# Gate (GRU) stage: the edge-count transpose, its PSUM evacuation and the reciprocal move behind the group loops

A Trainium2 kernel in raw Bass, reviewed for correctness before it was run.

## The reference

~~~python
import numpy as np
import jax
import jax.numpy as jnp
def _softmax(x, axis=-1):
    return jax.nn.softmax(x, axis=axis)
def _gelu(x):
    return jax.nn.gelu(x, approximate=True)
def _silu(x):
    return jax.nn.silu(x)
def _sigmoid(x):
    return jax.nn.sigmoid(x)
def _layernorm(x, axis=-1, eps=1e-05):
    m = jnp.mean(x, axis=axis, keepdims=True)
    v = jnp.var(x, axis=axis, keepdims=True)
    return (x - m) / jnp.sqrt(v + eps)
def _scatter_add(tgt, idx, src, axis=0):
    return tgt.at[idx].add(src)
def _segment_sum(src, seg, n):
    return jax.ops.segment_sum(src, seg, n)
kernel_name = 'mk_gnn_preln_d4_gnn_r8_bd3655'
def setup_inputs(seed: int=0):
    np.random.seed(seed)
    _w = jnp.asarray
    def _rec_inputs():
        import jax
        import jax.numpy as jnp
        _gk = jax.random.key(seed)
        x = -0.000202 + 1 * jax.random.normal(jax.random.fold_in(_gk, 1), (12500, 64), jnp.float32)
        _s = jax.random.randint(jax.random.fold_in(_gk, 2), (100000,), 0, 12500, jnp.int32)
        _d = jax.random.randint(jax.random.fold_in(_gk, 3), (100000,), 0, 12500, jnp.int32)
        _loop = jnp.arange(12500, dtype=jnp.int32)
        src = jnp.concatenate([_s, _d, _loop])
        dst = jnp.concatenate([_d, _s, _loop])
        _o = jnp.argsort(dst, stable=True)
        src = src[_o]
        dst = dst[_o]
        edge_attr_32 = 0.000102155 + 1.00015 * jax.random.normal(jax.random.fold_in(_gk, 12), (212500, 32), jnp.float32)
        edge_type_200 = jax.random.randint(jax.random.fold_in(_gk, 14), (212500,), 0, 200, jnp.int32)
        return (x, src, dst, edge_attr_32, edge_type_200)
    x, src, dst, edge_attr_32, edge_type_200 = _rec_inputs()
    def _L0_gnn_setup():
        import jax, jax.numpy as jnp
        import numpy as np
        N_ENT = 12500
        N_REL = 200
        D = 64
        E = 150000
        def _edge_norm(edge_index, num_ent):
            row, col = (edge_index[0], edge_index[1])
            ones = jnp.ones(row.shape[0], dtype=jnp.float32)
            deg = jax.ops.segment_sum(ones, row, num_segments=num_ent)
            deg_inv = jnp.where(deg > 0, jax.lax.rsqrt(jnp.maximum(deg, 1.0)), 0.0)
            return deg_inv[row] * deg_inv[col]
        key = jax.random.key(seed)
        k1, k2, k3, k4, k5 = jax.random.split(key, 5)
        x = jax.random.normal(k1, (N_ENT, D), dtype=jnp.float32)
        r = jax.random.normal(k2, (N_REL, D), dtype=jnp.float32)
        W = jax.random.normal(k3, (D, D), dtype=jnp.float32) * (1.0 / np.sqrt(D))
        edge_index = jax.random.randint(k4, (2, E), 0, N_ENT, dtype=jnp.int64)
        edge_type = jax.random.randint(k5, (E,), 0, N_REL, dtype=jnp.int64)
        return {'x': x, 'r': r, 'W': W, 'edge_index': edge_index, 'edge_type': edge_type}
    _L0_gnn_all = _L0_gnn_setup()
    _L0_gnn_in = {k: v for k, v in _L0_gnn_all.items() if k in ('r', 'W')}
    del _L0_gnn_all
    def _L1_gnn_setup():
        import jax, jax.numpy as jnp
        import numpy as np
        N_NODES = 12500
        N_EDGES = 125000
        NODE_DIM = 64
        EDGE_DIM = 32
        HIDDEN = 64
        def _unif(key, shape, fan_in):
            bound = 1.0 / np.sqrt(fan_in)
            return jax.random.uniform(key, shape, jnp.float32, -bound, bound)
        key = jax.random.key(seed)
        ks = jax.random.split(key, 11)
        node_features = jax.random.normal(ks[0], (N_NODES, NODE_DIM), jnp.float32)
        edge_index = jax.random.randint(ks[1], (2, N_EDGES), 0, N_NODES, dtype=jnp.int64)
        edge_features = jax.random.normal(ks[2], (N_EDGES, EDGE_DIM), jnp.float32)
        in_dim = 2 * NODE_DIM + EDGE_DIM
        W1 = _unif(ks[3], (HIDDEN, in_dim), in_dim)
        b1 = _unif(ks[4], (HIDDEN,), in_dim)
        W2 = _unif(ks[5], (HIDDEN, HIDDEN), HIDDEN)
        b2 = _unif(ks[6], (HIDDEN,), HIDDEN)
        w_ih = _unif(ks[7], (3 * NODE_DIM, HIDDEN), NODE_DIM)
        w_hh = _unif(ks[8], (3 * NODE_DIM, NODE_DIM), NODE_DIM)
        b_ih = _unif(ks[9], (3 * NODE_DIM,), NODE_DIM)
        b_hh = _unif(ks[10], (3 * NODE_DIM,), NODE_DIM)
        return {'node_features': node_features, 'edge_index': edge_index, 'edge_features': edge_features, 'W1': W1, 'b1': b1, 'W2': W2, 'b2': b2, 'w_ih': w_ih, 'w_hh': w_hh, 'b_ih': b_ih, 'b_hh': b_hh}
    _L1_gnn_all = _L1_gnn_setup()
    _L1_gnn_in = {k: v for k, v in _L1_gnn_all.items() if k in ('W1', 'b1', 'W2', 'b2', 'w_ih', 'w_hh', 'b_ih', 'b_hh')}
    del _L1_gnn_all
    def _L2_gnn_setup():
        import jax, jax.numpy as jnp
        import numpy as np
        N_NODES = 12500
        N_EDGES = 200000
        D = 64
        H = 128
        key = jax.random.key(seed)
        k = jax.random.split(key, 8)
        feat = jax.random.normal(k[0], (N_NODES, D), dtype=jnp.float32)
        edge_src = jax.random.randint(k[1], (N_EDGES,), 0, N_NODES, dtype=jnp.int32)
        edge_dst = jax.random.randint(k[2], (N_EDGES,), 0, N_NODES, dtype=jnp.int32)
        W1 = jax.random.normal(k[3], (D, H), dtype=jnp.float32) * (1.0 / np.sqrt(D))
        b1 = jnp.zeros((H,), dtype=jnp.float32)
        W2 = jax.random.normal(k[4], (H, D), dtype=jnp.float32) * (1.0 / np.sqrt(H))
        b2 = jnp.zeros((D,), dtype=jnp.float32)
        eps = jnp.zeros((1,), dtype=jnp.float32)
        return {'feat': feat, 'edge_src': edge_src, 'edge_dst': edge_dst, 'W1': W1, 'b1': b1, 'W2': W2, 'b2': b2, 'eps': eps}
    _L2_gnn_all = _L2_gnn_setup()
    _L2_gnn_in = {k: v for k, v in _L2_gnn_all.items() if k in ('W1', 'b1', 'W2', 'b2', 'eps')}
    del _L2_gnn_all
    def _L3_gnn_setup():
        import jax, jax.numpy as jnp
        import numpy as np
        N_NODES = 12500
        key = jax.random.key(seed)
        k1, k2, k3, k4, k5 = jax.random.split(key, 5)
        x = jax.random.normal(k1, (N_NODES, 64), dtype=jnp.float32)
        edge_index = jax.random.randint(k2, (2, 200000), 0, N_NODES, dtype=jnp.int32)
        W_l = jax.random.normal(k3, (64, 64), dtype=jnp.float32) * 0.1
        b_l = jax.random.normal(k4, (64,), dtype=jnp.float32) * 0.1
        W_r = jax.random.normal(k5, (64, 64), dtype=jnp.float32) * 0.1
        return {'x': x, 'edge_index': edge_index, 'W_l': W_l, 'b_l': b_l, 'W_r': W_r}
    _L3_gnn_all = _L3_gnn_setup()
    _L3_gnn_in = {k: v for k, v in _L3_gnn_all.items() if k in ('W_l', 'b_l', 'W_r')}
    del _L3_gnn_all
    return {'x': x, 'src': src, 'dst': dst, 'edge_attr_32': edge_attr_32, 'edge_type_200': edge_type_200, 'L0_gnn_r': _L0_gnn_in['r'], 'L0_gnn_W': _L0_gnn_in['W'], 'L1_gnn_W1': _L1_gnn_in['W1'], 'L1_gnn_b1': _L1_gnn_in['b1'], 'L1_gnn_W2': _L1_gnn_in['W2'], 'L1_gnn_b2': _L1_gnn_in['b2'], 'L1_gnn_w_ih': _L1_gnn_in['w_ih'], 'L1_gnn_w_hh': _L1_gnn_in['w_hh'], 'L1_gnn_b_ih': _L1_gnn_in['b_ih'], 'L1_gnn_b_hh': _L1_gnn_in['b_hh'], 'L2_gnn_W1': _L2_gnn_in['W1'], 'L2_gnn_b1': _L2_gnn_in['b1'], 'L2_gnn_W2': _L2_gnn_in['W2'], 'L2_gnn_b2': _L2_gnn_in['b2'], 'L2_gnn_eps': _L2_gnn_in['eps'], 'L3_gnn_W_l': _L3_gnn_in['W_l'], 'L3_gnn_b_l': _L3_gnn_in['b_l'], 'L3_gnn_W_r': _L3_gnn_in['W_r']}
def reference(x, src, dst, edge_attr_32, edge_type_200, L0_gnn_r, L0_gnn_W, L1_gnn_W1, L1_gnn_b1, L1_gnn_W2, L1_gnn_b2, L1_gnn_w_ih, L1_gnn_w_hh, L1_gnn_b_ih, L1_gnn_b_hh, L2_gnn_W1, L2_gnn_b1, L2_gnn_W2, L2_gnn_b2, L2_gnn_eps, L3_gnn_W_l, L3_gnn_b_l, L3_gnn_W_r):
    import jax
    import jax.numpy as jnp
    def _L0_gnn_ref(x, r, W, edge_index, edge_type):
        import jax, jax.numpy as jnp
        import numpy as np
        N_ENT = 12500
        N_REL = 200
        D = 64
        E = 150000
        def _edge_norm(edge_index, num_ent):
            row, col = (edge_index[0], edge_index[1])
            ones = jnp.ones(row.shape[0], dtype=jnp.float32)
            deg = jax.ops.segment_sum(ones, row, num_segments=num_ent)
            deg_inv = jnp.where(deg > 0, jax.lax.rsqrt(jnp.maximum(deg, 1.0)), 0.0)
            return deg_inv[row] * deg_inv[col]
        h_j = x[edge_index[1]]
        h_r = r[edge_type]
        composed = h_j
        msg = composed @ W
        norm = _edge_norm(edge_index, N_ENT)
        msg = msg * norm[:, None]
        out = jax.ops.segment_sum(msg, edge_index[0], num_segments=N_ENT)
        return out
    def _L1_gnn_ref(node_features, edge_index, edge_features, W1, b1, W2, b2, w_ih, w_hh, b_ih, b_hh):
        import jax, jax.numpy as jnp
        import numpy as np
        N_NODES = 12500
        N_EDGES = 125000
        NODE_DIM = 64
        EDGE_DIM = 32
        HIDDEN = 64
        def _unif(key, shape, fan_in):
            bound = 1.0 / np.sqrt(fan_in)
            return jax.random.uniform(key, shape, jnp.float32, -bound, bound)
        src, dst = (edge_index[0], edge_index[1])
        x = jnp.concatenate([node_features[src], node_features[dst], edge_features], axis=-1)
        h = jax.nn.relu(x @ W1.T + b1)
        messages = h @ W2.T + b2
        agg = jax.ops.segment_sum(messages, dst, num_segments=node_features.shape[0])
        gi = agg @ w_ih.T + b_ih
        gh = node_features @ w_hh.T + b_hh
        i_r, i_z, i_n = jnp.split(gi, 3, axis=-1)
        h_r, h_z, h_n = jnp.split(gh, 3, axis=-1)
        r = jax.nn.sigmoid(i_r + h_r)
        z = jax.nn.sigmoid(i_z + h_z)
        n = jnp.tanh(i_n + r * h_n)
        return (1.0 - z) * n + z * node_features
    def _L2_gnn_ref(feat, edge_src, edge_dst, W1, b1, W2, b2, eps):
        import jax, jax.numpy as jnp
        import numpy as np
        N_NODES = 12500
        N_EDGES = 200000
        D = 64
        H = 128
        neigh = jax.ops.segment_sum(feat[edge_src], edge_dst, num_segments=N_NODES)
        h = (1.0 + eps[0]) * feat + neigh
        h = jnp.maximum(h @ W1 + b1, 0.0) @ W2 + b2
        return h
    def _L3_gnn_ref(x, edge_index, W_l, b_l, W_r):
        import jax, jax.numpy as jnp
        import numpy as np
        N_NODES = 12500
        src = edge_index[0]
        dst = edge_index[1]
        msg = x[src]
        agg = jax.ops.segment_sum(msg, dst, num_segments=N_NODES)
        cnt = jax.ops.segment_sum(jnp.ones_like(dst, dtype=x.dtype), dst, num_segments=N_NODES)
        mean = agg / jnp.maximum(cnt, 1.0)[:, None]
        out = mean @ W_l.T + b_l + x @ W_r.T
        return jax.nn.relu(out)
    edge_index = jnp.stack([src, dst])
    h = jnp.maximum(_layernorm(x, axis=-1), 0.0)
    x = x + _L0_gnn_ref(h, L0_gnn_r, L0_gnn_W, edge_index, edge_type_200)
    h = jnp.maximum(_layernorm(x, axis=-1), 0.0)
    x = x + _L1_gnn_ref(h, edge_index, edge_attr_32, L1_gnn_W1, L1_gnn_b1, L1_gnn_W2, L1_gnn_b2, L1_gnn_w_ih, L1_gnn_w_hh, L1_gnn_b_ih, L1_gnn_b_hh)
    h = jnp.maximum(_layernorm(x, axis=-1), 0.0)
    x = x + _L2_gnn_ref(h, src, dst, L2_gnn_W1, L2_gnn_b1, L2_gnn_W2, L2_gnn_b2, L2_gnn_eps)
    h = jnp.maximum(_layernorm(x, axis=-1), 0.0)
    x = x + _L3_gnn_ref(h, edge_index, L3_gnn_W_l, L3_gnn_b_l, L3_gnn_W_r)
    return x
_drawn_inputs = setup_inputs
def setup_inputs(seed=0):
    import zlib
    import numpy as np
    out = dict(_drawn_inputs(seed))
    spreads = {'L2_gnn_b1': (0.0, 0.616), 'L2_gnn_b2': (0.0, 0.425)}
    factors = {'L1_gnn_b_hh': 3.662, 'L3_gnn_b_l': 2.973}
    for name, (base, spread) in spreads.items():
        noise = np.random.default_rng([zlib.crc32(name.encode()), seed]).standard_normal(out[name].shape)
        drawn = base * np.exp(spread * noise) if base else spread * noise
        out[name] = jnp.asarray(drawn.astype(out[name].dtype))
    for name, factor in factors.items():
        out[name] = (out[name] * factor).astype(out[name].dtype)
    return out
~~~

## The kernel before

This version failed with a data race:

~~~text
PsumBankConflict: PSUM bank conflict (core 0): Activation READ(ps_ht5) and the earlier PE WRITE(ps_ht5) both use PSUM bank 6, partitions 0-31, and nothing orders them: the earlier instruction is PE instruction #17451 and engine Activation is only synchronized with PE instructions through #17442. Two engines may not access one 2048-byte PSUM bank within the same 32-partition quadrant at the same time, reads included and whether or not their bytes overlap (here partitions 0-127 on PE and 0-127 on Activation): the bank is one single-ported RAM per partition and the hardware does not arbitrate. On trn2 the NEFF runs to completion and NRT reports TRAINIUM_NC_ERROR_TYPE_PSUM_COLLISION (NRT_EXEC_COMPLETED_WITH_ERR, code 1004), a colliding read can return corrupted data and a colliding Activation or DVE write is mostly dropped; measured for every pairing of a PE write, an Activation read or write and a DVE read or write in one block, clean across quadrants and across banks. Order the two with a semaphore wait, or put them on different banks. (neuron-cc's scheduler fences such pairs, in a pass concourse does not run; Tile serializes the accesses to each PSUM bank.)
[cut]
~~~

Parts that the change does not touch are left out, as marked.

~~~python
from contextlib import ExitStack
import concourse.bass as bass
from concourse import mybir
ALU = mybir.AluOpType
ACT = mybir.ActivationFunctionType
AX_X = mybir.AxisListType.X
F32 = mybir.dt.float32
BF16 = mybir.dt.bfloat16
I32 = mybir.dt.int32
P = 128
N_NODES = 12500
N_EDGES = 212500
F = 64
EDGE_F = 32
HID = 128
J = 104
NP = J * P
JG = 4
GN = JG * P
GROUPS = J // JG
CHUNKS = 4
JC = J // CHUNKS
K = 8
ST = K * P
SUPERS = -(-N_EDGES // ST)
SUPERS += SUPERS % 2
HALF = SUPERS // 2
TILES = SUPERS * K
EP = TILES * P
PAD_NODE = N_NODES
PARTS = 4
PACK = P
BASE_MAX = NP - P
EPS = 1e-5
RING = 4
TURNS = SUPERS // RING
LANDED = 16 * K
# ... lines 38 to 46 left out
def gnn_kernel(nc, x_in, src_steps, src_cols, dst_cols, edge_t, w0bd, w1ab, w1c, w2x, wihx, whx,
               w21, b21, w22, b22, eps_in, wl3, wr3b, out):
    with ExitStack() as ctx:
        def sb(c, name, shape, dt=F32):
            return c.enter_context(nc.sbuf_tensor(name, shape, dt))
        def psum(c, name, shape, dt=F32):
            return c.enter_context(nc.psum_tensor(name, shape, dt))
        def lasting_sem(name):
            return ctx.enter_context(nc.semaphore(name))
        stage_sems = []
        def sem(name):
            stage_sems.append(nc.alloc_semaphore(name=name))
# ... lines 59 to 63 left out
        u_tab = nc.dram_tensor("u_tab", [NP, F], F32).ap()
        a_tab = nc.dram_tensor("a_tab", [NP, F], F32).ap()
        b_tab = nc.dram_tensor("b_tab", [NP, F], F32).ap()
        h2_tab = nc.dram_tensor("h2_tab", [NP, F], F32).ap()
        h3_tab = nc.dram_tensor("h3_tab", [NP, F], F32).ap()
        parts = [nc.dram_tensor(f"part{k}", [NP + P, F], F32).ap() for k in range(PARTS)]
        cnt_tab = nc.dram_tensor("cnt_tab", [J, P], F32).ap()
# ... lines 71 to 80 left out
        dinv = sb(ctx, "dinv", [P, J])
        rcnt = sb(ctx, "rcnt", [P, J])
        base_all = sb(ctx, "base_all", [P, SUPERS + 1])
        meta = sb(ctx, "meta", [1, SUPERS], I32)
        meta_lag = sb(ctx, "meta_lag", [1, SUPERS], I32)
        cumx = sb(ctx, "cumx", [1, SUPERS], I32)
        ident = sb(ctx, "ident", [P, P])
        identb = sb(ctx, "identb", [P, P], BF16)
        iotab = sb(ctx, "iotab", [P, P], BF16)
# ... lines 90 to 113 left out
        class Norm:
# ... lines 115 to 138 left out
            def rescale(self, dve, c):
                st, cc = self.st, self.chunks[c]
                width = cc.stop - cc.start
                dve.wait_ge(rooted, self.chunks_before + c + 1)
                self.small(dve, dve.reciprocal(st[:, 1, cc], st[:, 4, cc]))
                if self.scale is not None:
                    self.small(dve, dve.tensor_tensor(st[:, 1, cc], st[:, 1, cc], self.scale[:, cc], ALU.mult))
                dve.scalar_tensor_tensor(out=h_nm[:, cc, :], in0=h_nm[:, cc, :], scalar=0.0,
                                         in1=st[:, 1, cc, None].to_broadcast([P, width, F]), op0=ALU.max,
                                         op1=ALU.mult).then_inc(normed, 1)
            def vector(self, dve):
# ... lines 150 to 169 left out
        with ExitStack() as ph:
# ... lines 171 to 199 left out
            with nc.Block() as block:
# ... lines 201 to 219 left out
                def _(act):
# ... lines 221 to 226 left out
                    act.wait_ge(w_loaded, 16 * (len(loads) + 1))
                    nc.scalar.activation(w2x_sb[0:F, F + 1:F + 2], w2x_sb[0:F, F:F + 1], ACT.Copy,
                                         scale=-1.0).then_inc(b2_negated, 1)
                    act.wait_ge(deg_ready, 1)
                    nc.scalar.activation(deg[:, 2, :], deg[:, 0, :], ACT.Sqrt).then_inc(deg_rooted, 1)
                    norm.activation(act)
                    act.wait_ge(gate_folded, 1)
                    nc.scalar.activation(wc_sb[:, :], ps_wc[0:F + 2, 0:4 * F], ACT.Copy).then_inc(gate_kept, 1)
                @block.vector
                def _(dve):
# ... lines 237 to 247 left out
                    step(dve.tensor_copy(iota_k[:, :, :], iotab[:, :, None].to_broadcast([P, P, K])))
                    step(dve.tensor_scalar(ident[:, :], iotab[:, :], pidx[:, 0:1], None, ALU.is_equal))
                    step(dve.tensor_scalar(identb[:, :], iotab[:, :], pidx[:, 0:1], None, ALU.is_equal))
                    step(dve.tensor_scalar(earlier[:, :], iotab[:, :], pidx[:, 0:1], None, ALU.is_lt))
# ... lines 252 to 271 left out
                    dve.tensor_reduce(range_p[:, 0, :], by_step, AX_X, ALU.min).then_inc(ranges_ready, 1)
                    dve.tensor_reduce(range_p[:, 1, :], by_step, AX_X, ALU.max).then_inc(ranges_ready, 1)
                    settled()
                    dve.sem_inc(codes_ready, 1)
# ... lines 276 to 286 left out
                    for c in range(2):
                        step(dve.tensor_reduce(range_c[:, c, 0:1], ps_t[0:HALF, c, :], AX_X, ALU.min))
                        step(dve.tensor_reduce(range_c[:, c, 1:2], ps_t[0:HALF, 2 + c, :], AX_X, ALU.max))
                    settled()
                    step(dve.tensor_tensor(range_c[:, :, 2], range_c[:, :, 1], range_c[:, :, 0], ALU.subtract))
# ... lines 292 to 321 left out
                    dve.wait_ge(counted, SUPERS)
                    step(dve.tensor_scalar(deg[:, 0, :], ps_deg[:, 0:J], 1.0, None, ALU.max))
                    step(dve.tensor_scalar(deg[:, 1, :], ps_deg[:, 0:J], 0.0, None, ALU.is_gt))
                    settled()
                    dve.sem_inc(deg_ready, 1)
                    dve.wait_ge(deg_rooted, 1)
                    step(dve.reciprocal(dinv[:, :], deg[:, 2, :]))
                    settled()
                    step(dve.tensor_tensor(dinv[:, :], dinv[:, :], deg[:, 1, :], ALU.mult))
# ... lines 331 to 334 left out
                def _(pe):
# ... lines 336 to 338 left out
                    for c in range(2):
                        for m in range(2):
                            last = pe.transpose(ps_t[0:HALF, 2 * m + c, :], range_p[:, m, c * HALF:(c + 1) * HALF],
                                                ident[:, :])
                    last.then_inc(ranges_turned, 1)
                    pe.matmul(ps_deg[:, 0:J], identb[:, :], zero_b[:, 0:J], start=True, stop=False,
# ... lines 345 to 355 left out
                    for c in range(2):
                        for row, column in enumerate((0, 2, 3)):
                            last = pe.matmul(ps_b[:, row, c * P:c * P + HALF],
                                             range_c[:, c, column:column + 1].to_broadcast([HALF, P]),
                                             ident[0:HALF, 0:HALF], start=True, stop=True)
                    last.then_inc(ranges_spread, 1)
                    pe.wait_ge(b2_negated, 1)
# ... lines 363 to 375 left out
        with ExitStack() as ph:
# ... lines 377 to 401 left out
            with nc.Block() as block:
# ... lines 403 to 419 left out
                def _(dve):
                    def relate(b, s):
                        need(dve, dst_spread, s - 1)
                        dve.tensor_scalar(rel[:, b, :], dstf[:, bass.ds(s * K, K)], base_all[:, bass.ds(s, 1)], -1.0,
                                          ALU.subtract, ALU.max).then_inc(rel_f, 1)
                        dve.wait_ge(rel_f, s + 1)
                        dve.tensor_scalar(relb[:, b, :], rel[:, b, :], float(P), None, ALU.min).then_inc(rel_ready, 1)
                    relate(0, 0)
                    for i in first_then_loop(dve, HALF):
                        for b in range(2):
# ... lines 430 to 457 left out
                            with dve.If(more > 0):
# ... lines 459 to 461 left out
                                with dve.Fori(0, more) as w:
                                    hold(dve, dstx_spread, seen + w + 1)
                                    dve.tensor_scalar(relx[:, :], relx[:, :], -float(P), None, ALU.add)
                                    dve.drain()
                                    dve.tensor_scalar(relxb[:, :], relx[:, :], -1.0, float(P), ALU.max,
                                                      ALU.min).then_inc(relx_ready, 1)
                                    hold(dve, msg_main, s + 1)
# ... lines 469 to 532 left out
                def _(act):
                    def copy_total(b, s, i_of):
                        act.wait_ge(tot_done, s + 1)
                        for k in range(PARTS, K):
                            hold(act, slot_done[b][k], 16 * i_of)
                        nc.scalar.activation(total[:, b, :, :], ps_tot[:, b, :, :], ACT.Copy).then_inc(tot_copied, 1)
                    for i in first_then_loop(act, HALF):
                        for b in range(2):
# ... lines 541 to 544 left out
                            hold(act, tot_done, s - 1)
                            nc.scalar.activation(msg[:, b, :, :], ps_msg[:, b, :, :], ACT.Copy).then_inc(msg_copied, 1)
                    copy_total(1, SUPERS - 1, HALF - 1)
                @block.gpsimd
# ... lines 549 to 566 left out
        with ExitStack() as ph:
# ... lines 568 to 576 left out
            HJ = J // 2
# ... lines 578 to 581 left out
            with nc.Block() as block:
# ... lines 583 to 626 left out
                def _(pe):
                    for i in first_then_loop(pe, GROUPS // 2):
                        for b in range(2):
# ... lines 630 to 632 left out
                            for q in range(2):
                                last = pe.transpose(ps_at[:, b, q, :],
                                                    agg[:, b, 2 * q:2 * q + 2, :].rearrange("p a f -> p (a f)"),
                                                    ident[:, :])
                            last.then_inc(agg_turned, 1)
                            pe.wait_ge(agg_t_ready, g + 1)
# ... lines 639 to 644 left out
                def _(act):
                    for i in first_then_loop(act, GROUPS // 2):
                        for b in range(2):
                            g = 2 * i + b
                            act.wait_ge(agg_turned, g + 1)
                            need(act, out_ready, g - 1)
                            nc.scalar.activation(agg_t[:, b, :, :], ps_at[:, b, 0:2, :], ACT.Copy).then_inc(agg_t_ready, 1)
            c3.close()
            norm = Norm(ph, 1, smalls_before=5 * CHUNKS)
            h_st = sb(ph, "h_st", [P, 2, JG, F])
            h_t = sb(ph, "h_t", [P, 2, 2, P])
            ab = sb(ph, "ab", [P, 2, 2, JG, F])
            ps_ht = psum(ph, "ps_ht", [P, 2, 4, P])
            ps_ab = psum(ph, "ps_ab", [P, 2, 2, 4 * F])
            staged, turned, turned_copied, ab_done, ab_copied = (
                sem(f"n1_{n}") for n in ("staged", "turned", "turned_copied", "ab_done", "ab_copied"))
            ab_out = [sem(f"n1_ab_out{b}") for b in range(2)]
            with nc.Block() as block:
# ... lines 663 to 682 left out
                def _(pe):
                    for i in first_then_loop(pe, GROUPS // 2):
                        for b in range(2):
# ... lines 686 to 688 left out
                            for q in range(2):
                                last = pe.transpose(ps_ht[:, b, q, :],
                                                    h_st[:, b, 2 * q:2 * q + 2, :].rearrange("p a f -> p (a f)"),
                                                    ident[:, :])
                            last.then_inc(turned, 1)
                            pe.wait_ge(turned_copied, g + 1)
# ... lines 695 to 699 left out
                def _(act):
                    norm.activation(act)
                    for i in first_then_loop(act, GROUPS // 2):
                        for b in range(2):
                            g = 2 * i + b
                            act.wait_ge(turned, g + 1)
                            need(act, ab_done, g - 1)
                            nc.scalar.activation(h_t[:, b, :, :], ps_ht[:, b, 0:2, :], ACT.Copy).then_inc(turned_copied, 1)
                @block.sync
                def _(sp):
# ... lines 710 to 736 left out
        with ExitStack() as ph:
# ... lines 738 to 762 left out
            with nc.Block() as block:
# ... lines 764 to 787 left out
                def _(dve):
# ... lines 789 to 797 left out
                    def relate(b, s):
                        need(dve, dst_spread, s - 1)
                        need(dve, hot_ready, s - 1)
                        dve.tensor_scalar(rel[:, b, :], dstf[:, bass.ds(s * K, K)], base_all[:, bass.ds(s, 1)], -1.0,
                                          ALU.subtract, ALU.max).then_inc(rel_f, 1)
                        dve.wait_ge(rel_f, s + 1)
                        dve.tensor_scalar(relb[:, b, :], rel[:, b, :], float(P), None, ALU.min).then_inc(rel_ready, 1)
# ... lines 805 to 826 left out
                    for i in first_then_loop(dve, TURNS):
                        for r in range(RING):
# ... lines 829 to 840 left out
                            with dve.If(more > 0):
# ... lines 842 to 845 left out
                                with dve.If(own_more > 0):
# ... lines 847 to 849 left out
                                    with dve.Fori(0, own_more) as w:
                                        hold(dve, dstx_spread, seen + w + 1)
                                        dve.tensor_scalar(relx[:, :], relx[:, :], -float(P), None, ALU.add)
                                        dve.drain()
                                        dve.tensor_scalar(relxb[:, :], relx[:, :], -1.0, float(P), ALU.max,
                                                          ALU.min).then_inc(relx_ready, 1)
                                        hold(dve, pre_main, s + 1)
# ... lines 857 to 892 left out
                            with pe.Fori(0, more) as w:
                                hold(pe, segx_hot, seen + w + 1)
                                for k in range(K):
                                    last = pe.matmul(ps_seg[0:F + 1, b, 0, :], act_rows[:, b, k, :], hot[:, b, k, :],
                                                     start=(k == 0), stop=(k == K - 1))
                                last.then_inc(segx_done, 1)
                    for started in (dstx_spread, prex_done, segx_done):
                        pe.sem_inc(started, 1)
                    spread(0, 0)
                    for i in first_then_loop(pe, TURNS):
                        for r in range(RING):
                            s = RING * i + r
                            b = r % 2
                            last_base, more = window_parts_of(s, pe, meta_lag)
                            first = isinstance(s, int) and s == 0
                            hold(pe, pre_added, s - 1)
                            hold(pe, edge_in[r], 16 * i + 16)
                            for k in range(K):
                                pe.matmul(ps_pre[:, b, k, :], edge[:, r, k * P:(k + 1) * P], w1c_sb[:, :],
                                          start=(k == 0), stop=False, skip_group_check=True)
                            if not first:
                                sum_by_node(1 - b, s - 1)
                            pe.wait_ge(win_in[r], 16 * i + 16)
                            pe.wait_ge(hot_t_ready, s + 1)
                            for k in range(K):
                                last = pe.matmul(ps_pre[:, b, k, :], hot_t[:, b, k, :], b_win[:, r, :], start=False,
                                                 stop=False, skip_group_check=True)
                            last.then_inc(pre_main, 1)
                            with pe.If(more > 0):
                                if not first:
                                    further_sums(1 - b, s - 1)
                                own_base, own_more = window_parts_of(s, pe)
                                with pe.If(own_more > 0):
                                    seen = before(pe, s)
                                    with pe.Fori(0, own_more) as w:
                                        hold(pe, relx_ready, seen + w + 1)
                                        for k in range(K):
                                            last = pe.matmul(ps_dst[:, k, :], relxb[:, k:k + 1].to_broadcast([P, P]),
                                                             identb[:, :], start=True, stop=True)
                                        last.then_inc(dstx_spread, 1)
                                        hold(pe, hotx_ready, seen + w + 1)
                                        hold(pe, win_x, (seen + w + 1) * 16)
                                        for k in range(K):
                                            last = pe.matmul(ps_pre[:, b, k, :], hot_t[:, b, k, :], b_win[:, r, :],
                                                             start=False, stop=False, skip_group_check=True)
                                        last.then_inc(prex_done, 1)
                                pe.drain()
                            pe.matmul(ps_pre[:, b, K - 1, :], zero_t[:, :], b_win[:, r, :], start=False, stop=True,
                                      skip_group_check=True).then_inc(pre_done, 1)
                            spread(1 - b, s + 1)
                    sum_by_node(1, SUPERS - 1)
                    further_sums(1, SUPERS - 1)
                @block.scalar
                def _(act):
                    act.wait_ge(ones_ready, 1)
                    for i in first_then_loop(act, TURNS):
                        for r in range(RING):
                            s = RING * i + r
                            b = r % 2
                            hold(act, pre_added, s + 1)
                            nc.scalar.activation(act_rows[:, b, :, 0:F], pre[:, b, :, :], ACT.Relu).then_inc(act_ready, 1)
        end_stage()
        with ExitStack() as ph:
            GBUF = 3
            HBUF = 2
            CNT_AT = GROUPS // 2
            ends = (8, 15, 21, GROUPS)
            norm = Norm(ph, 2, smalls_before=9 * CHUNKS, bounds=[0] + [e * JG for e in ends])
            h_t = sb(ph, "h_t5", [P, HBUF, 2, P])
            rz = sb(ph, "rz", [P, GBUF, JG, 2 * F])
            cand = sb(ph, "cand", [P, GBUF, JG, F])
            new = sb(ph, "new", [P, GBUF, JG, F])
            mix = sb(ph, "mix", [P, GBUF, JG, F])
            cnt_j = sb(ph, "cnt_j", [J, P])
            cnt_n = sb(ph, "cnt_n", [P, J])
            ps_g = psum(ph, "ps_g", [P, GBUF, JG, 4 * F])
            ps_ht = psum(ph, "ps_ht5", [P, HBUF, 4, P])
            cnt_out, cnt_back, cnt_turned, cnt_copied, cnt_max = (
                sem(f"n2_{n}") for n in ("cnt_out", "cnt_back", "cnt_turned", "cnt_copied", "cnt_max"))
            h_turned, h_t_ready, g_done, rz_ready, rh, pre_n, n_ready, d1, d2, d3, x_done = (
                sem(f"n2_{n}") for n in ("h_turned", "h_t_ready", "g_done", "rz_ready", "rh", "pre_n", "n_ready", "d1",
                                         "d2", "d3", "x_done"))
            with nc.Block() as block:
                @block.sync
                def _(sp):
                    sp.dma_start(cnt_tab.rearrange("(a j) p -> a (j p)", a=1), acc_t[F:F + 1, :]).then_inc(cnt_out, 16)
                    sp.wait_ge(cnt_out, 16)
                    sp.dma_start(cnt_j[:, :], cnt_tab).then_inc(cnt_back, 16)
                    sp.wait_ge(cnt_back, 16)
                    norm.store(sp, h2_tab, 1)
                @block.tensor
                def _(pe):
                    def turn(g):
                        if g >= HBUF:
                            pe.wait_ge(h_t_ready, g - HBUF + 1)
                        for q in range(2):
                            j = g * JG + 2 * q
                            last = pe.transpose(ps_ht[:, g % HBUF, q, :],
                                                h_nm[:, j:j + 2, :].rearrange("p a f -> p (a f)"), ident[:, :])
                        last.then_inc(h_turned, 1)
                    turn(0)
                    for g in range(GROUPS):
                        if g + 1 < GROUPS:
                            turn(g + 1)
                        pe.wait_ge(h_t_ready, g + 1)
                        if g >= GBUF:
                            pe.wait_ge(pre_n, g - GBUF + 1)
                        for q in range(JG):
                            j = g * JG + q
                            pe.matmul(ps_g[:, g % GBUF, q, :], acc_t[0:F + 2, j * P:(j + 1) * P], wc_sb[:, :],
                                      start=True, stop=False, skip_group_check=True)
                            last = pe.matmul(ps_g[:, g % GBUF, q, 0:3 * F], h_t[:, g % HBUF, q // 2, :],
                                             whx_sb[:, q % 2, :], start=False, stop=True, skip_group_check=True)
                        last.then_inc(g_done, 1)
                        if g == CNT_AT:
                            pe.wait_ge(cnt_back, 16)
                            pe.transpose(ps_ht[:, 0, 2, 0:J], cnt_j[:, :], ident[0:J, 0:J]).then_inc(cnt_turned, 1)
                @block.scalar
                def _(act):
                    def keep_turned(g):
                        act.wait_ge(h_turned, g + 1)
                        if g >= HBUF:
                            act.wait_ge(g_done, g - HBUF + 1)
                        nc.scalar.activation(h_t[:, g % HBUF, :, :], ps_ht[:, g % HBUF, 0:2, :],
                                             ACT.Copy).then_inc(h_t_ready, 1)
                    def tanh(g):
                        act.wait_ge(pre_n, g + 1)
                        if g >= GBUF:
                            act.wait_ge(d3, g - GBUF + 1)
                        nc.scalar.activation(new[:, g % GBUF, :, :], cand[:, g % GBUF, :, :],
                                             ACT.Tanh).then_inc(n_ready, 1)
                    keep_turned(0)
                    keep_turned(1)
                    for g in range(GROUPS):
                        act.wait_ge(g_done, g + 1)
                        if g >= GBUF:
                            act.wait_ge(d2, g - GBUF + 1)
                        nc.scalar.activation(rz[:, g % GBUF, :, :], ps_g[:, g % GBUF, :, 0:2 * F],
                                             ACT.Sigmoid).then_inc(rz_ready, 1)
                        if g + 2 < GROUPS:
                            keep_turned(g + 2)
                        if g >= 1:
                            tanh(g - 1)
                        if g == CNT_AT + 1:
                            act.wait_ge(cnt_turned, 1)
                            nc.scalar.activation(cnt_n[:, :], ps_ht[:, 0, 2, 0:J], ACT.Copy).then_inc(cnt_copied, 1)
                        for c, end in enumerate(ends[:-1]):
                            if g == end + 3:
                                norm.square(act, c)
                            if g == end + 4:
                                norm.root(act, c)
                    tanh(GROUPS - 1)
                    norm.square(act, CHUNKS - 1)
                    norm.root(act, CHUNKS - 1)
                @block.gpsimd
                def _(pool):
                    for g in range(GROUPS):
                        cols = slice(g * JG, (g + 1) * JG)
                        b = g % GBUF
                        pool.wait_ge(n_ready, g + 1)
                        if g >= GBUF:
                            pool.wait_ge(x_done, g - GBUF + 1)
                        pool.tensor_tensor(mix[:, b, :, :], h_nm[:, cols, :], new[:, b, :, :], ALU.subtract).then_inc(d1, 1)
                        pool.wait_ge(d1, g + 1)
                        pool.tensor_tensor(mix[:, b, :, :], mix[:, b, :, :], rz[:, b, :, F:2 * F], ALU.mult).then_inc(d2, 1)
                        pool.wait_ge(d2, g + 1)
                        pool.tensor_tensor(mix[:, b, :, :], mix[:, b, :, :], new[:, b, :, :], ALU.add).then_inc(d3, 1)
                @block.vector
                def _(dve):
                    def update(g):
                        cols = slice(g * JG, (g + 1) * JG)
                        dve.wait_ge(d3, g + 1)
                        dve.tensor_tensor(x_nm[:, cols, :], x_nm[:, cols, :], mix[:, g % GBUF, :, :],
                                          ALU.add).then_inc(x_done, 1)
                    for g in range(GROUPS):
                        b = g % GBUF
                        dve.wait_ge(rz_ready, g + 1)
                        if g >= GBUF:
                            dve.wait_ge(n_ready, g - GBUF + 1)
                        dve.tensor_tensor(cand[:, b, :, :], rz[:, b, :, 0:F], ps_g[:, b, :, 2 * F:3 * F],
                                          ALU.mult).then_inc(rh, 1)
                        dve.wait_ge(rh, g + 1)
                        dve.tensor_tensor(cand[:, b, :, :], cand[:, b, :, :], ps_g[:, b, :, 3 * F:4 * F],
                                          ALU.add).then_inc(pre_n, 1)
                        if g >= 2:
                            update(g - 2)
                        if g == CNT_AT + 3:
                            dve.wait_ge(cnt_copied, 1)
                            dve.tensor_scalar(rcnt[:, :], cnt_n[:, :], -1.0, 1.0, ALU.add, ALU.max).then_inc(cnt_max, 1)
                            dve.wait_ge(cnt_max, 1)
                            dve.reciprocal(rcnt[:, :], rcnt[:, :]).then_inc(cnt_max, 1)
                        for c, end in enumerate(ends[:-1]):
                            if g == end + 2:
                                dve.wait_ge(x_done, end)
                                norm.center(dve, c)
                            if g == end + 4:
                                norm.variance(dve, c)
                            if g == end + 5:
                                norm.rescale(dve, c)
                    update(GROUPS - 2)
                    update(GROUPS - 1)
                    dve.wait_ge(x_done, GROUPS)
                    norm.center(dve, CHUNKS - 1)
                    norm.variance(dve, CHUNKS - 1)
                    norm.rescale(dve, CHUNKS - 1)
        def edge_sums(layer, table):
            with ExitStack() as ph:
                idx = sb(ph, f"idx{layer}", [P, RING, K], I32)
                rows_of = sb(ph, f"h_rows{layer}", [P, RING, K, F])
                rel = sb(ph, f"rel{layer}", [P, K])
                hot = sb(ph, f"hot{layer}", [P, 2, K, P])
                ps_seg = psum(ph, f"ps_seg{layer}", [P, 2, 4, P])
                ps_iota = psum(ph, f"ps_iota{layer}", [P, 4, P])
                idx_in = [sem(f"l{layer}_idx_in{r}") for r in range(RING)]
                landed = [sem(f"l{layer}_landed{r}") for r in range(RING)]
                cleared, iota_set, rel_ready, hot_ready, seg_main, seg_done, acc_done, segx_hot, segx_done = (
                    sem(f"l{layer}_{n}") for n in ("cleared", "iota_set", "rel_ready", "hot_ready", "seg_main",
                                                   "seg_done", "acc_done", "segx_hot", "segx_done"))
                with nc.Block() as block:
                    @block.sync
                    def _(sp):
                        load_indices(sp, idx, idx_in, landed)
                    @block.gpsimd
                    def _(pool):
                        gather_rows(pool, idx, idx_in, table, rows_of, landed, seg_done)
                    @block.vector
                    def _(dve):
                        def one_hots(b, offsets):
                            return dve.tensor_tensor(hot[:, b, :, :], ps_iota[:, 0:1, :].to_broadcast([P, K, P]),
                                                     offsets[:, :, None].to_broadcast([P, K, P]), ALU.is_equal)
                        dve.tensor_copy(ps_iota[:, 0, :], iotab[:, :]).then_inc(iota_set, 1)
                        dve.memset(acc_t[0:F, :], 0.0).then_inc(cleared, 1)
                        dve.wait_ge(iota_set, 1)
                        dve.wait_ge(cleared, 1)
                        for i in first_then_loop(dve, TURNS):
                            for r in range(RING):
                                s = RING * i + r
                                b = r % 2
                                base, more = window_parts_of(s, dve)
                                hold(dve, hot_ready, s)
                                dve.tensor_scalar(rel[:, :], dstf[:, bass.ds(s * K, K)], base_all[:, bass.ds(s, 1)],
                                                  None, ALU.subtract).then_inc(rel_ready, 1)
                                hold(dve, seg_done, s - 1)
                                hold(dve, rel_ready, s + 1)
                                one_hots(b, rel).then_inc(hot_ready, 1)
                                cols = acc_t[0:F, bass.ds(base, P)]
                                hold(dve, acc_done, s)
                                hold(dve, seg_main, s + 1)
                                dve.tensor_tensor(cols, cols, ps_seg[0:F, b, 0, :], ALU.add).then_inc(acc_done, 1)
                                with dve.If(more > 0):
                                    seen = before(dve, s)
                                    hold(dve, acc_done, s + 1)
                                    hold(dve, hot_ready, s + 1)
                                    with dve.Fori(0, more) as w:
                                        dve.tensor_scalar(rel[:, :], rel[:, :], -float(P), None, ALU.add)
                                        dve.drain()
                                        one_hots(b, rel).then_inc(segx_hot, 1)
                                        hold(dve, segx_done, seen + w + 1)
                                        far = acc_t[0:F, bass.ds(further(dve, base, w), P)]
                                        dve.tensor_tensor(far, far, ps_seg[0:F, b, 0, :], ALU.add)
                                        dve.drain()
                    @block.tensor
                    def _(pe):
                        for i in first_then_loop(pe, TURNS):
                            for r in range(RING):
                                s = RING * i + r
                                b = r % 2
                                word = pe.value_load(meta[0:1, bass.ds(s, 1)], min_val=0, max_val=BASE_MAX * PACK + PACK - 1)
                                more = word % PACK
                                pe.wait_ge(hot_ready, s + 1)
                                need(pe, acc_done, s - 1)
# ... lines 1164 to 1180 left out
        with ExitStack() as ph:
# ... lines 1182 to 1192 left out
            with nc.Block() as block:
# ... lines 1194 to 1201 left out
                def _(pe):
                    def turn(b, g):
                        pe.wait_ge(staged, g + 1)
                        hold(pe, z_ready, g - 1)
                        for q in range(JG):
                            last = pe.transpose(ps_h[:, b, q * P:(q + 1) * P], h_st[:, b, q, :], ident[:, :])
                        last.then_inc(turned, 1)
                    def mlp(b, g):
# ... lines 1210 to 1270 left out
        with ExitStack() as ph:
# ... lines 1272 to 1281 left out
            with nc.Block() as block:
# ... lines 1283 to 1292 left out
                def _(pe):
                    pe.wait_ge(ones_set, 1)
                    for i in first_then_loop(pe, GROUPS // 2):
                        for b in range(2):
# ... lines 1297 to 1299 left out
                            for q in range(JG):
                                last = pe.transpose(ps_h[:, b, q * P:(q + 1) * P], h_st[:, b, q, :], ident[:, :])
                            last.then_inc(turned, 1)
                            pe.wait_ge(acc_staged, g + 1)
# ... lines 1304 to 1315 left out
                def _(act):
                    for i in first_then_loop(act, GROUPS // 2):
                        for b in range(2):
                            g = 2 * i + b
                            act.wait_ge(turned, g + 1)
                            need(act, r_done, g - 1)
                            nc.scalar.activation(h_t[0:F, b, :], ps_h[:, b, :], ACT.Copy).then_inc(h_t_ready, 1)
                @block.vector
                def _(dve):
                    dve.memset(h_t[F:F + 1, :, :], 1.0).then_inc(ones_set, 1)
                    for i in first_then_loop(dve, GROUPS // 2):
                        for b in range(2):
# ... lines 1328 to 1331 left out
                            dve.tensor_tensor(lin[:, b, :, :], ps_l[:, b, 0:JG, :],
                                              rcnt[:, cols, None].to_broadcast([P, JG, F]), ALU.mult).then_inc(meaned, 1)
                            dve.wait_ge(meaned, g + 1)
                            dve.wait_ge(r_done, g + 1)
# ... lines 1336 to 1338 left out
                            dve.scalar_tensor_tensor(out=x_nm[:, cols, :], in0=lin[:, b, :, :], scalar=0.0,
                                                     in1=x_nm[:, cols, :], op0=ALU.max, op1=ALU.add).then_inc(x_done, 1)
                @block.sync
                def _(sp):
# ... lines 1343 to 1399 left out
def kernel(**inputs):
# ... lines 1401 to 1406 left out
    aps = {n: nc.dram_tensor(n, a.shape, mybir.dt.from_np(a.dtype), kind="ExternalInput").ap()
           for n, a in arrays.items()}
    aps["out"] = nc.dram_tensor("out", (NP, F), F32, kind="ExternalOutput").ap()
# ... lines 1410 to 1413 left out
~~~

## The change

The gate stage turns the per-node edge counts from a row into the node-major layout with one PE transpose, which borrows spare columns in the bank of `ps_ht5` slot 0. The change issues that transpose after the last group on PE, its ACT copy after the last norm step and the two DVE operations on `rcnt` at the end of the vector program. By then every ACT read of the turned node features has finished, so the borrowed bank has one user at a time. The unrolled pipeline over 26 groups and the interleaved layer norm stay as they were.

~~~diff
--- before.py
+++ after.py
@@ -954,9 +954,8 @@
         end_stage()
         with ExitStack() as ph:
             GBUF = 3
             HBUF = 2
-            CNT_AT = GROUPS // 2
             ends = (8, 15, 21, GROUPS)
             norm = Norm(ph, 2, smalls_before=9 * CHUNKS, bounds=[0] + [e * JG for e in ends])
             h_t = sb(ph, "h_t5", [P, HBUF, 2, P])
             rz = sb(ph, "rz", [P, GBUF, JG, 2 * F])
@@ -1003,11 +1002,10 @@
                                       start=True, stop=False, skip_group_check=True)
                             last = pe.matmul(ps_g[:, g % GBUF, q, 0:3 * F], h_t[:, g % HBUF, q // 2, :],
                                              whx_sb[:, q % 2, :], start=False, stop=True, skip_group_check=True)
                         last.then_inc(g_done, 1)
-                        if g == CNT_AT:
-                            pe.wait_ge(cnt_back, 16)
-                            pe.transpose(ps_ht[:, 0, 2, 0:J], cnt_j[:, :], ident[0:J, 0:J]).then_inc(cnt_turned, 1)
+                    pe.wait_ge(cnt_back, 16)
+                    pe.transpose(ps_ht[:, 0, 2, 0:J], cnt_j[:, :], ident[0:J, 0:J]).then_inc(cnt_turned, 1)
                 @block.scalar
                 def _(act):
                     def keep_turned(g):
                         act.wait_ge(h_turned, g + 1)
@@ -1032,19 +1030,18 @@
                         if g + 2 < GROUPS:
                             keep_turned(g + 2)
                         if g >= 1:
                             tanh(g - 1)
-                        if g == CNT_AT + 1:
-                            act.wait_ge(cnt_turned, 1)
-                            nc.scalar.activation(cnt_n[:, :], ps_ht[:, 0, 2, 0:J], ACT.Copy).then_inc(cnt_copied, 1)
                         for c, end in enumerate(ends[:-1]):
                             if g == end + 3:
                                 norm.square(act, c)
                             if g == end + 4:
                                 norm.root(act, c)
                     tanh(GROUPS - 1)
                     norm.square(act, CHUNKS - 1)
                     norm.root(act, CHUNKS - 1)
+                    act.wait_ge(cnt_turned, 1)
+                    nc.scalar.activation(cnt_n[:, :], ps_ht[:, 0, 2, 0:J], ACT.Copy).then_inc(cnt_copied, 1)
                 @block.gpsimd
                 def _(pool):
                     for g in range(GROUPS):
                         cols = slice(g * JG, (g + 1) * JG)
@@ -1075,13 +1072,8 @@
                         dve.tensor_tensor(cand[:, b, :, :], cand[:, b, :, :], ps_g[:, b, :, 3 * F:4 * F],
                                           ALU.add).then_inc(pre_n, 1)
                         if g >= 2:
                             update(g - 2)
-                        if g == CNT_AT + 3:
-                            dve.wait_ge(cnt_copied, 1)
-                            dve.tensor_scalar(rcnt[:, :], cnt_n[:, :], -1.0, 1.0, ALU.add, ALU.max).then_inc(cnt_max, 1)
-                            dve.wait_ge(cnt_max, 1)
-                            dve.reciprocal(rcnt[:, :], rcnt[:, :]).then_inc(cnt_max, 1)
                         for c, end in enumerate(ends[:-1]):
                             if g == end + 2:
                                 dve.wait_ge(x_done, end)
                                 norm.center(dve, c)
@@ -1094,8 +1086,12 @@
                     dve.wait_ge(x_done, GROUPS)
                     norm.center(dve, CHUNKS - 1)
                     norm.variance(dve, CHUNKS - 1)
                     norm.rescale(dve, CHUNKS - 1)
+                    dve.wait_ge(cnt_copied, 1)
+                    dve.tensor_scalar(rcnt[:, :], cnt_n[:, :], -1.0, 1.0, ALU.add, ALU.max).then_inc(cnt_max, 1)
+                    dve.wait_ge(cnt_max, 1)
+                    dve.reciprocal(rcnt[:, :], rcnt[:, :]).then_inc(cnt_max, 1)
         def edge_sums(layer, table):
             with ExitStack() as ph:
                 idx = sb(ph, f"idx{layer}", [P, RING, K], I32)
                 rows_of = sb(ph, f"h_rows{layer}", [P, RING, K, F])
~~~

## The check

The check is the build for the chip, then a run in the instruction-level simulator with its race detector on. The run must end, and the outputs must be finite and agree with the reference within bounds. The ways it can end:

A. it passes
B. a data race: two accesses to the same memory (SBUF, PSUM or DRAM) that nothing orders, a PSUM bank conflict among them
C. a semaphore race: a wait that different increments can meet, or an increment or clear that is not ordered with a wait and can change what the wait sees
D. deadlock or hang: instructions wait on each other for ever, whether the build finds the cycle, the simulator stops, or the run times out
E. NaN or inf turns up in an output or on the way
F. wrong values: finite, but they differ from the reference by more than the check allows
G. a read of memory that was never written or still holds another tile's data, or an access out of bounds
H. the build refuses the kernel: no space, an operand or instruction that the hardware rules do not allow, or a check of the builder such as low-precision accumulation
I. the chip stops the program with an error

## The review, before the run

**The reported conflict.** `ps_g` takes 12 KiB (banks 0-5) and `ps_ht5` 4 KiB (banks 6 and 7, one per slot). Before the change, the count transpose followed the g=13 matmuls into bank 6. `keep_turned(14)` read the same bank, ordered only behind `turn(14)`. Eight matmuls and one transpose match #17442 to #17451. The PSUM page of the Trainium skill says that different columns of one bank still collide.

Now PE has passed `pe.wait_ge(h_t_ready, g + 1)` with g=25, so all 26 ACT reads are over before the transpose. ACT reads the result behind `act.wait_ge(cnt_turned, 1)`, and no later write touches bank 6. This is closed.

**Count chain.**
- `cnt_back` reaches 16 from one DMA, behind `cnt_out`.
- `cnt_copied` orders ACT before DVE.
- `cnt_max` reaches 1 before the in-place reciprocal.
- PE needs nothing from the ACT tail, so the move adds no cycle.

**Pipeline buffers.**
- `ps_g`: PE waits for `pre_n` at g-2, which means both DVE reads of group g-3 are done. The ACT read precedes them through `rz_ready`.
- `rz`: ACT waits for `d2` at g-2. The DVE read of r is covered through `pre_n` and `g_done`.
- `cand`: `n_ready` at g-2 covers the tanh that read it. `new`: `d3`. `mix`: `x_done`.
- `h_t`: ACT waits for `g_done` at g-1 of the group it keeps.
- `keep_turned(g+2)` needs `turn(g+2)`, which PE issues in iteration g+1 after `h_t_ready` g+1. There is no cycle.
- `h_nm`: `center` for a chunk follows `x_done >= end`, which is behind the Pool and PE reads of those groups.

**Interleaved norm, trip by trip.** `GROUPS` = 104 // 4 = 26, so g runs 0..25. `ends[:-1]` is (8, 15, 21).

| chunk | center (end+2) | square (end+3) | root / variance (end+4) | rescale (end+5) |
|---|---|---|---|---|
| 0 | 10 | 11 | 12 | 13 |
| 1 | 17 | 18 | 19 | 20 |
| 2 | 23 | 24 | 25 | **26** |

The condition `if g == end + 5: norm.rescale(dve, c)` is never true for chunk 2, because 26 lies outside `range(GROUPS)`. The tail after the loop runs `center`, `variance` and `rescale` for `CHUNKS - 1` only, that is chunk 3. No shown line calls `norm.rescale(dve, 2)`.

`rescale` is the operation that ends in `.then_inc(normed, 1)`, so this stage gives three increments for four chunks. `norm.store(sp, h2_tab, 1)` on the sync engine must wait for normalised chunks before it stores them. Its body is left out, but the counting in `rescale` (`self.chunks_before + c + 1`) suggests the same form for `normed`.

In that form the third increment, made by chunk 3, releases the store of chunk 2 with columns 84..103 partly unfinished: chunk 2 (columns 60..83) is centred but neither clipped by `max` nor scaled. The wait for the fourth increment is never met. SP stays there and the block cannot end. DVE itself does not stall, since all four roots run on ACT.

If `store` did not count to four, columns 60..83 of `h_nm` and of `h2_tab` would still be unnormalised.

The earlier run stopped around group 14, before this point, so its report says nothing about it. The diff leaves these lines as they were.

**Numerics.** `rcnt` uses count minus 1, floored at 1. This fits a count row that starts at one, as the negated b2 column suggests. fp32 throughout; nothing points to NaN.

**Least trust:** the `g == end + 5` test on DVE for `end` = 21, together with the tail that handles only the last chunk.

Chances: A 5%, B 6%, C 2%, D 78%, E 1%, F 6%, G 1%, H 1%, I 0%.

Forecast: D

## The result

The version deadlocked.

~~~text
DeadlockException: Deadlock detected!
simulate(): machine quiescent with 5 timeline(s) still parked — deadlock:
  core 0 I-6115: parked on SemWait { wait: SyncWait { sync_type: semaphore, id: 121, ant_name: Some("normed"), wait_mode: sem_ge_imm, wait_value: Some(12), wait_reg: None }, receive_overhead_ns: 0 }
  core 0 I-7124: parked on SemWait { wait: SyncWait { sync_type: semaphore, id: 97, ant_name: Some("barrier_Pool_Activation_PE_DVE_SP_release"), wait_mode: sem_ge_imm, wait_value: Some(1), wait_reg: None }, receive_overhead_ns: 4 }
  core 0 I-7126: parked on SemWait { wait: SyncWait { sync_type: semaphore, id: 97, ant_name: Some("barrier_Pool_Activation_PE_DVE_SP_release"), wait_mode: sem_ge_imm, wait_value: Some(1), wait_reg: None }, receive_overhead_ns: 12 }
  core 0 I-7128: parked on SemWait { wait: SyncWait { sync_type: semaphore, id: 97, ant_name: Some("barrier_Pool_Activation_PE_DVE_SP_release"), wait_mode: sem_ge_imm, wait_value: Some(1), wait_reg: None }, receive_overhead_ns: 11 }
  core 0 I-7132: parked on SemWait { wait: SyncWait { sync_type: semaphore, id: 96, ant_name: Some("barrier_Pool_Activation_PE_DVE_SP_gather"), wait_mode: sem_ge_imm, wait_value: Some(4), wait_reg: None }, receive_overhead_ns: 8 }
  Core 0: PE waits for PL, PL waits for PE.
  The program has branches, so an instruction said to be still to come may never run.
  Core 0: PE is stuck at I-7126 (EventSemaphore, just after kernel.py:1007): barrier_Pool_Activation_PE_DVE_SP_release (Sem97) is 0 and must be >= 1. PL I-7133 (EventSemaphore, just before kernel.py:61) would add 4, but comes 1 instruction after I-7132, where PL is stuck; 9 more instructions would add to it.
  Core 0: PL is stuck at I-7132 (EventSemaphore, just before kernel.py:61): barrier_Pool_Activation_PE_DVE_SP_gather (Sem96) is 3 and must be >= 4. PE I-7138 (Drain, just before kernel.py:1156) would add 1, but comes 1 instruction after I-7126, where PE is stuck; 36 more instructions would add to it.
  Core 0: SP is stuck at I-6115 (DMACopy, kernel.py:168): normed (Sem121) is 11 and must be >= 12. DVE I-8913 (TensorScalarPtr, kernel.py:146) would add 1, but comes 343 instructions after I-7128, where DVE is stuck; 3 more instructions would add to it.
  Core 0: DVE is stuck at I-7128 (EventSemaphore, just after kernel.py:1093): barrier_Pool_Activation_PE_DVE_SP_release (Sem97) is 0 and must be >= 1. PL I-7133 (EventSemaphore, just before kernel.py:61) would add 4, but comes 1 instruction after I-7132, where PL is stuck; 9 more instructions would add to it.
  ... the rest is left out
~~~

## The repair

A later version passed the same check. Against the failing version:

~~~diff
--- before.py
+++ after.py
@@ -1026,21 +1026,21 @@
                         if g >= GBUF:
                             act.wait_ge(d2, g - GBUF + 1)
                         nc.scalar.activation(rz[:, g % GBUF, :, :], ps_g[:, g % GBUF, :, 0:2 * F],
                                              ACT.Sigmoid).then_inc(rz_ready, 1)
                         if g + 2 < GROUPS:
                             keep_turned(g + 2)
                         if g >= 1:
                             tanh(g - 1)
                         for c, end in enumerate(ends[:-1]):
+                            if g == end + 2:
+                                norm.square(act, c)
                             if g == end + 3:
-                                norm.square(act, c)
-                            if g == end + 4:
                                 norm.root(act, c)
                     tanh(GROUPS - 1)
                     norm.square(act, CHUNKS - 1)
                     norm.root(act, CHUNKS - 1)
                     act.wait_ge(cnt_turned, 1)
                     nc.scalar.activation(cnt_n[:, :], ps_ht[:, 0, 2, 0:J], ACT.Copy).then_inc(cnt_copied, 1)
                 @block.gpsimd
                 def _(pool):
                     for g in range(GROUPS):
@@ -1068,24 +1068,24 @@
                             dve.wait_ge(n_ready, g - GBUF + 1)
                         dve.tensor_tensor(cand[:, b, :, :], rz[:, b, :, 0:F], ps_g[:, b, :, 2 * F:3 * F],
                                           ALU.mult).then_inc(rh, 1)
                         dve.wait_ge(rh, g + 1)
                         dve.tensor_tensor(cand[:, b, :, :], cand[:, b, :, :], ps_g[:, b, :, 3 * F:4 * F],
                                           ALU.add).then_inc(pre_n, 1)
                         if g >= 2:
                             update(g - 2)
                         for c, end in enumerate(ends[:-1]):
-                            if g == end + 2:
+                            if g == end + 1:
                                 dve.wait_ge(x_done, end)
                                 norm.center(dve, c)
+                            if g == end + 3:
+                                norm.variance(dve, c)
                             if g == end + 4:
-                                norm.variance(dve, c)
-                            if g == end + 5:
                                 norm.rescale(dve, c)
                     update(GROUPS - 2)
                     update(GROUPS - 1)
                     dve.wait_ge(x_done, GROUPS)
                     norm.center(dve, CHUNKS - 1)
                     norm.variance(dve, CHUNKS - 1)
                     norm.rescale(dve, CHUNKS - 1)
                     dve.wait_ge(cnt_copied, 1)
                     dve.tensor_scalar(rcnt[:, :], cnt_n[:, :], -1.0, 1.0, ALU.add, ALU.max).then_inc(cnt_max, 1)
~~~

## Which parts matter

Each of these was run through the same check:

- only the part of the repair at lines 1035 to 1037 (from `if g == end + 3:`) of the failing version: deadlocked, as before
- only the part of the repair at lines 1077 to 1082 (from `if g == end + 2:`) of the failing version: passed the check

## Why

**The fault.** In the DVE loop of the gate stage, `for g in range(GROUPS)` runs g = 0 to 25, since `GROUPS` = 104 // 4 = 26. The norm of each early chunk hangs on an equality test against g: `if g == end + 5:` followed by `norm.rescale(dve, c)`. `ends[:-1]` is (8, 15, 21), so the tests ask for g = 13, 20 and 26. The value 26 never occurs, and chunk 2 is never rescaled. The tail after the loop calls `norm.rescale(dve, CHUNKS - 1)`, which is chunk 3 only.

`rescale` ends in `.then_inc(normed, 1)`. Norm 2 is the third norm of four chunks. Norms 0 and 1 account for 8 increments, and this stage gives 3 instead of 4. The sum is 11, and the stage's last chunk needs 8 + 4 = 12. The message has the same numbers: SP at I-6115 (kernel.py:168) finds `normed (Sem121) is 11 and must be >= 12`.

**How the machine stops.** In code order, SP's DMA lies inside the gate stage's block. DVE has run its whole program for that block, through the reciprocal at line 1093, and is parked at I-7128 just after it, in the barrier that follows. The next increment of `normed` is I-8913, 343 instructions later.

So SP waits for DVE, and DVE waits for the barrier's release from PL. PL waits for a gather of 4 that stands at 3. Three timelines are parked on the release and SP is the one absent, so the missing arrival is most simply SP's.

The tool's headline, `PE waits for PL, PL waits for PE`, describes the barrier and not the cause. PE sits just after kernel.py:1007, behind its count transpose. The PE drain named as able to add to the gather comes after the instruction where PE already waits.

**The change.** The diff moved the count transpose, its ACT copy and the two `rcnt` operations. PE and DVE ran past their shares, and this run reports no bank conflict. The `end + 5` test stands unchanged in the version before, where the race was reported first. That version with the race removed in some other way was not run.

**The repair.** The DVE part decides. `center` moves to `end + 1`, `variance` to `end + 3` and `rescale` to `end + 4`. For chunk 2 these are g = 22, 24 and 25, all inside the loop, so the fourth increment exists. Run alone, this part passed the check.

For `end` = 8 the earlier `center` is sound. At g = 9, `update(g - 2)` has just issued `update(7)`, which gives the eighth `x_done`, and `dve.wait_ge(x_done, end)` still guards the read.

The ACT part moves `square` and `root` one trip earlier. Alone it deadlocked too; the report of that run is not shown. With `root` at `end + 3` on ACT and `variance` still at `end + 4` on DVE, it may have stopped earlier and at another wait. Even in the failing version `root` for chunk 2 fell at g = 25, within range, so ACT skipped nothing. This part keeps ACT in step with the earlier DVE schedule.

The DVE part is a cure and not a way round the check: the missing operation now runs, and the outputs agree with the reference. Moving only the `rescale` test to `end + 4`, or adding `norm.rescale(dve, 2)` to the tail, is not run.

**Not settled.** The body of `norm.store` is left out, so it is not shown whether chunk 2's columns (60 to 83) had already been stored unscaled on the eleventh increment. The run stopped before any output could be compared.

## On a chip

The same program would hang on a chip: no instruction that can still run raises `normed` to 12, and the Trainium skill's page "Debugging Trainium Hangs" names an unsatisfiable semaphore wait as a usual cause of a kernel hang. This rests on that page and on the count of increments in the code; a chip run is not shown (not run).

## The review in hindsight

The review named the cause and chose the right letter. The deciding step was the table of norm trips, which put real values of g beside each `g == end + n` test and found "**26**" outside `range(GROUPS)`. It then checked the tail, counted three increments of `normed` for four chunks, and placed the stuck wait on SP with DVE running on. The message confirms this with 11 against 12.

It also did not stop at the changed lines. The count chain and the bank were closed first, and the run supports that, since PE and DVE reached the barrier behind their moved instructions.

One sentence is muddled: "releases the store of chunk 2 with columns 84..103 partly unfinished". Columns 84 to 103 are chunk 3, which is finished when its own `rescale` gives that increment. The unscaled columns are 60 to 83, as the same sentence goes on to say. This did not affect the forecast.

## What to carry to other kernels

When a software pipeline hangs side work on equality tests such as `g == end + n`, work out the largest trip each test asks for and compare it with the loop's last trip; a test that lands outside drops the work silently. Then count increments of each semaphore over the loop and the tail together against the largest wait. Do this also for lines that a change leaves alone, because an earlier failure can hide a later one. In a deadlock report, the timeline parked on a data semaphore is a better start than those parked on the barrier.
